# A change to a kernel

A Trainium2 kernel in raw Bass. Each change is traced through the code before it is run; then its result is given, and at the end why.

## The inputs

From the reference program:

~~~python
kernel_name = 'mk_gnn_preln_d2_gnn_r32_71ac7e'
~~~

The reference program's inputs, by name, type and shape:

~~~text
x: float32 [3125, 128]
src: int32 [53125]
dst: int32 [53125]
edge_attr_128: float32 [53125, 128]
L0_gnn_W1l: float32 [128, 128]
L0_gnn_b1: float32 [128]
L0_gnn_W1r: float32 [128, 128]
L0_gnn_W2l: float32 [128, 128]
L0_gnn_b2: float32 [128]
L0_gnn_W2r: float32 [128, 128]
L0_gnn_W3l: float32 [128, 128]
L0_gnn_b3: float32 [128]
L0_gnn_W3r: float32 [128, 128]
L1_gnn_We1: float32 [128, 128]
L1_gnn_be1: float32 [128]
L1_gnn_We2: float32 [128, 128]
L1_gnn_be2: float32 [128]
L1_gnn_Wu1: float32 [128, 128]
L1_gnn_bu1: float32 [128]
L1_gnn_Wu2: float32 [128, 128]
L1_gnn_bu2: float32 [128]
L1_gnn_eps: float32 [1]
~~~

## The kernel

This version passes the check below. Parts that the changes do not touch are left out, as marked.

~~~python
from contextlib import ExitStack
import numpy as np
import concourse.bass as bass
from concourse import mybir
ALU = mybir.AluOpType
ACT = mybir.ActivationFunctionType
AX = mybir.AxisListType
F32 = mybir.dt.float32
BF16 = mybir.dt.bfloat16
I32 = mybir.dt.int32
F16 = mybir.dt.float16
U8 = mybir.dt.uint8
F8 = mybir.dt.float8e4
P = 128
# ... lines 15 to 20 left out
SAGE = ("W1l", "W1r", "W2l", "W2r", "W3l", "W3r")
GINE = ("We1", "We2", "Wu1", "Wu2")
class Shapes:
    def __init__(self, n_nodes, n_edges):
        self.N, self.E = n_nodes, n_edges
        self.NP = 125
        self.NB = n_nodes // self.NP
# ... lines 28 to 34 left out
        self.NC = -(-self.NB // self.NBC)
# ... lines 36 to 48 left out
        self.W = max(hi - lo for lo, hi in self.window)
# ... lines 50 to 62 left out
    def cols(self, c):
        return c * self.NBC * self.NP, self.node_end[c]
# ... lines 65 to 80 left out
    def pieces(self, g):
        lo, hi = self.window[g]
        return [(c, max(lo, self.cols(c)[0]), min(hi, self.node_end[c])) for c in range(self.NC)
                if max(lo, self.cols(c)[0]) < min(hi, self.node_end[c])]
    def blocks(self, c):
        return range(c * self.NBC, min(self.NB, (c + 1) * self.NBC))
class Plan:
# ... lines 88 to 91 left out
    def __init__(self, s):
        self.GB = s.GB
        self.at = {}
        for c in range(s.NC):
            self.put("cent0", 8 + 2 * c, c)
            self.put("square0", 8 + 2 * c, c)
            self.put("var0", 10 + 2 * c, c)
# ... lines 99 to 109 left out
        self.units = {}
        ends = self.dense(s)
        for n, e in enumerate(ends):
            l, q = n // s.NC, n % s.NC
            if l == 0:
                counted = min(s.build_group[q] + (10 if q + 2 < s.NC else 7), s.GB + 4)
                self.put("count", counted, q)
                self.put("rcnt", self.dve(counted), q)
            agg = self.dve(e)
            self.put("agg", agg, n)
            o = agg + 2 if agg < s.GB else agg + 1
            if l == 0:
                self.put("mix", o, n)
            elif l + 1 < LAYERS:
                self.put("mix", e, n)
                self.put("join", e, n)
            else:
                o = e
                self.put("mix", e - 1, n)
                self.put("keep_own", e - 1, q)
            if l + 1 < LAYERS:
                self.put("relu", o, n)
                self.turn(o + 3 if o + 3 < s.GB else o + 1, n + s.NC)
            else:
                self.put("residual", o, q)
                self.put("cent", o + 1, q)
                self.put("square", o + 1, q)
                self.put("var", o + 2, q)
                self.put("std", o + 2, q)
                self.put("inv", o + 2, q)
# ... lines 140 to 153 stand in the diff
        return self.at.get((name, slot), [])
    def dve(self, slot):
        return min(slot + self.LEAD, max(slot, self.GB))
    def turn(self, slot, k):
        later = slot + 6 if slot < self.GB else slot
        self.put("turn", slot, k)
        self.put("high", slot, k)
        self.put("rest", self.dve(slot), k)
        self.put("mid", later, k)
        self.put("low", self.dve(later), k)
    def dense(self, s):
        ends, slot, budget = [], 0, 0.0
        for n in range(LAYERS * s.NC):
            lo, hi = s.cols(n % s.NC)
            cost = (hi - lo) / (s.NBC * s.NP)
            if n < s.NC:
                slot, budget = (slot, budget) if slot > s.build_group[n] + 1 else (s.build_group[n] + 2, 0.0)
            for b in range(s.NB):
                for i in range(self.PARTS):
                    while budget >= (self.RATE if slot < s.GB else self.AFTER):
                        budget -= self.RATE if slot < s.GB else self.AFTER
                        slot += 1
                    budget += cost
                    self.units.setdefault(slot, []).append((n, b, i))
            ends.append(slot)
        return ends
RING = 10
SB_RING = 5
PS_RING = 2
def carve(base, offset, dims, dt):
    size = {F32: 4, I32: 4, F16: 2, BF16: 2, U8: 1}[dt]
    n = size
    for d in dims:
        n *= d
    v = base[:, offset:offset + n]
    if dt != U8:
        v = v.bitcast(dt)
    if len(dims) == 2:
        v = v.rearrange("p (a b) -> p a b", b=dims[1])
    if len(dims) == 3:
        v = v.rearrange("p (a b c) -> p a b c", b=dims[1], c=dims[2])
    return v, offset + -(-n // 32) * 32
def fast_path(nc, s, t, table, counts, inv, outT, spill):
    plan = Plan(s)
    NC, NB, NP, EP, GB, NT, N = s.NC, s.NB, s.NP, s.EP, s.GB, s.NT, s.N
    T, G, W, FT = s.FTG, s.FG, s.W, s.FT
    U, KEPT = 5, 3
    EVEN = NP + NP % 2
    CALM = GB + 8
    KEYS = s.A_COLS + s.DW * NB - s.B_FROM
    CHUNK = s.NBC * NP
    HALF = 3 * s.NBC
    DIRECT = s.NC - 2
    HEAD = s.DT * s.NX
    EA, RW, ZS, PR, MS, OH, AG = 5, 6, 3, 3, 5, 5, 2
    AHEAD, OH_AHEAD = 2, 2
    SELECT = 12
    CENTRE = NP * NB // 2
# ... lines 212 to 217 stand in the diff
            k[name] = ctx.enter_context(nc.sbuf_tensor("f_" + name, shape, dt))
            return k[name]
        ps = ctx.enter_context(nc.psum_tensor("f_ps", [P, 8 * BANK], F32))
        ident, mean, cent = sb("ident", [P, P]), sb("mean", [P, P]), sb("cent", [P, P])
        weights = {n: sb(n, [P, D]) for n in SAGE + GINE}
        col = {n: sb(n, [P, 1]) for n in ("b1", "b2", "b3", "bu1", "bu2", "eps1", "epsln")}
        be1, unit = sb("be1", [P, D]), sb("unit", [P, 1])
        be2, be2rest, be2parts = sb("be2", [P, D]), sb("be2rest", [P, D]), sb("be2parts", [P, 3, D], BF16)
        ones = sb("ones", [P, P], BF16)
        src_idx = sb("src_idx", [P, NT], I32)
        table_idx = sb("table_idx", [P, FT], I32)
        group_ends = sb("group_ends", [1, 2, G], I32)
        first, last = sb("first", [1, NT], I32), sb("last", [1, NT], I32)
        key, low = sb("key", [P, NT]), sb("low", [P, NT])
        dst_abs = sb("dst_abs", [P, FT])
        next_key = sb("next_key", [P, NT], F16)
        iota = sb("iota", [P, CHUNK], F16)
        xT, hT, rcntT = sb("xT", [P, N]), sb("hT", [P, N]), sb("rcntT", [P, N])
        parts = sb("parts", [P, 2 * 3, NB, D], BF16)
        work = sb("work", [P, 2, CHUNK])
        rest = sb("rest", [P, 2, s.NBC * D])
        c25 = sb("c25", [P, N], U8)
        flag = sb("flag", [P, 4])
        adj = sb("adj", [P, NB, -(-(N + s.DW) // 4) * 4], U8)
        flat = adj[:, :, :].rearrange("p b n -> p (b n)")
        region = sb("region", [P, 19968], U8)[:, :]
        keys, o = carve(region, 0, (U, KEYS), F16)
        lows, o = carve(region, o, (U, s.DT, P), F16)
        nexts, o = carve(region, o, (s.DG, NB), F16)
        iota_i, _ = carve(region, 0, (CHUNK,), I32)
# ... lines 248 to 250 left out
        early = rcntT[:, :].bitcast(U8)
# ... lines 252 to 265 left out
        uT = rcntT
        x_rows = parts[:, 3:6, :, :].rearrange("p a b d -> p (a b d)")[:, 0:2 * NB * D].bitcast(F32).rearrange(
            "p (b d) -> p b d", d=D)
        spare = parts[:, 0:3, :, :].rearrange("p a b d -> p (a b d)")
        select = spare[:, 0:SELECT * T * P].rearrange("p (a n) -> p a n", n=T * P)
        src_rows = spare[:, SELECT * T * P:(SELECT + 4) * T * P].bitcast(I32).rearrange("p (a n) -> p a n", n=T * P)
        offset = spare[:, (SELECT + 4) * T * P:(SELECT + 6) * T * P].bitcast(F16).rearrange("p (a n) -> p a n", n=T * P)
        place_i, place = sb("place_i", [P, 1], I32), sb("place", [P, 1])
        std0, shift0 = sb("std0", [P, NB]), sb("shift0", [P, NB])
        cinv, rstd = sb("cinv", [P, NB]), sb("rstd", [P, NB])
        sem = semaphores(nc, ctx, "f_")
        idx_in, first_in, dst_in, small_in, sage_in, gine_in = (
            sem("idx_in"), sem("first_in"), sem("dst_in"), sem("small_in"), sem("sage_in"), sem("gine_in"))
        x_in, xT_in = [sem(f"x_in{i}") for i in range(2)], [sem(f"xT_in{i}") for i in range(2)]
        idx_rest, dst_rest, blank = sem("idx_rest"), sem("dst_rest"), sem("blank")
        made, eye, keyed = sem("made"), sem("eye"), sem("keyed")
        chain = sem("chain")
        onehots, nexts_in, summed, kept = sem("onehots"), sem("nexts_in"), sem("summed"), sem("kept")
        centred0, squared0, var0_ready, std0_ready, scaled0, normed0, hT_kept = (
            sem("centred0"), sem("squared0"), sem("var0_ready"), sem("std0_ready"), sem("scaled0"), sem("normed0"),
            sem("hT_kept"))
        centred, squared, var_ready, std_ready, inverted, normed = (
            sem("centred"), sem("squared"), sem("var_ready"), sem("std_ready"), sem("inverted"), sem("normed"))
        turned, high, rest_ready, mid, lowest = (sem("turned"), sem("high"), sem("rest_ready"), sem("mid"),
                                                 sem("lowest"))
        dense_done, agg_kept, mixed, active, x2_ready = (sem("dense_done"), sem("agg_kept"), sem("mixed"),
                                                         sem("active"), sem("x2_ready"))
        joined, own_kept = sem("joined"), sem("own_kept")
        count_out = sem("count_out")
        count_in = [sem(f"count_in{i}") for i in range(2)]
# ... lines 296 to 302 stand in the diff
        placed, offset_ready, select_ready, selected = (sem("placed"), sem("offset_ready"), sem("select_ready"),
                                                        sem("selected"))
        src_in = [sem(f"src_in{i}") for i in range(2)]
        ea_in = [sem(f"ea_in{i}") for i in range(EA)]
        gathered = [sem(f"gathered{i}") for i in range(RW)]
        z_ready, pre_ready, msg_ready = sem("z_ready"), sem("pre_ready"), sem("msg_ready")
        oh_ready, agg_done, taken = sem("oh_ready"), sem("agg_done"), sem("taken")
        node_mixed, node_summed, up_mixed, up_active, down_mixed, node_added, stored = (
            sem("node_mixed"), sem("node_summed"), sem("up_mixed"), sem("up_active"), sem("down_mixed"),
            sem("node_added"), sem("stored"))
        tile_in, dst_tile_in, abs_ready = sem("tile_in"), sem("dst_tile_in"), sem("abs_ready")
        order_in, checked, flagged, be2_ready = sem("order_in"), sem("checked"), sem("flagged"), sem("be2_ready")
        cleared, repeats = sem("cleared"), sem("repeats")
        def build_ps(g):
            return (g % KEPT) * BANK
        def dense_ps(n):
            return (3 + n % 2) * BANK
        O_PS, T_PS, COUNT_PS = 5 * BANK, 6 * BANK, 7 * BANK
        CENT_PS, VAR_PS = 7 * BANK, 6 * BANK
        VAR0_PS, MEAN0_PS = 5 * BANK, 5 * BANK + 2 * s.NBC * s.NC
        def cent0_ps(c):
            return (3 + c % 2) * BANK
        def rows_ps(q):
            return (q % 2) * BANK
        def width(c):
            lo, hi = s.cols(c)
            return hi - lo
        def at(a, c):
            lo, hi = s.cols(c)
            return a[:, lo:hi]
        def h_rows(c):
            b = s.blocks(c)
            return x_rows[0:NP, b[0]:b[-1] + 1, :].rearrange("p b d -> p (b d)")
        def columns(a, c):
            b = s.blocks(c)
            return a[0:NP, b[0]:b[-1] + 1]
        def in_nodes(a, c):
            lo, hi = s.cols(c)
            return a[lo:hi]
        def part(l, i, c):
            b = s.blocks(c)
            return parts[0:NP, (l % 2) * 3 + i, b[0]:b[-1] + 1, :].rearrange("p b d -> p (b d)")
        def rest_rows(j):
            return rest[0:NP, j % 2, 0:len(s.blocks(j % NC)) * D]
        def t_rows(c):
            return ps[0:NP, T_PS:T_PS + len(s.blocks(c)) * D]
# ... lines 349 to 356 left out
        def agg_ps(c, lo, hi):
            o = (ZS + 1 + c % AG) * BANK - s.cols(c)[0]
            return ps[:, o + lo:o + hi]
# ... lines 360 to 362 left out
        def grow_rows(c):
            return grows[0:NP, c % 2, 0:len(s.blocks(c)) * D]
        def rest3_rows(c):
            return rest[0:NP, c % 2, 0:len(s.blocks(c)) * D]
        def src_columns(i):
            g = s.picked[i]
            return t["src_row"][s.tile(g) * P:s.tile(g + 1) * P].partition_broadcast(P)
# ... lines 370 to 373 left out
        def _(sp):
            sp.dma_start(src_idx[0:EP, 0:HEAD], t["src_pt"][:, 0:HEAD]).then_inc(idx_in, 16)
            for i in range(2):
                sp.dma_start(firsts[0:EP, i, 0:HEAD], t["firsts"][i * NT:i * NT + HEAD].partition_broadcast(EP)
# ... lines 378 to 381 left out
            for i in range(2):
                sp.dma_start(firsts[0:EP, i, HEAD:NT],
                             t["firsts"][i * NT + HEAD:(i + 1) * NT].partition_broadcast(EP)).then_inc(dst_rest, 16)
# ... lines 385 to 388 left out
            sp.dma_start(xT[:, HALF * NP:N], t["xT"][:, HALF * NP:N]).then_inc(xT_in[1], 16)
            sp.dma_start(x_rows[0:NP, 0:HALF, :], t["x"][0:HALF * NP, :].rearrange("(b p) d -> p b d", p=NP)
                         ).then_inc(x_in[0], 16)
            sp.dma_start(x_rows[0:NP, HALF:NB, :], t["x"][HALF * NP:N, :].rearrange("(b p) d -> p b d", p=NP)
# ... lines 393 to 398 left out
            sp.dma_start(col["eps1"][:, :], t["L1_gnn_eps"].partition_broadcast(P)).then_inc(small_in, 16)
            sp.dma_start(be1[:, :], t["L1_gnn_be1"].partition_broadcast(P)).then_inc(small_in, 16)
            sp.dma_start(be2[:, :], t["L1_gnn_be2"].partition_broadcast(P)).then_inc(small_in, 16)
# ... lines 402 to 406 left out
            sp.wait_ge(blank, 1)
            for q in range(NC):
                lo, hi = s.cols(q)
                sp.wait_ge(kept, s.build_group[q] + 1)
                sp.dma_start(counts[:, lo:hi].rearrange("(a b) n -> a b n", a=1),
                             adj[P - 1:P, :, lo:hi]).then_inc(count_out, 16)
                sp.wait_ge(count_out, 16 * (q + 1))
                sp.dma_start(c25[0:NB, lo:hi], counts[:, lo:hi]).then_inc(count_in[q % 2], 16)
                if q >= DIRECT:
                    continue
                sp.wait_ge(rcnt_ready, q + 1)
                sp.dma_start(in_nodes(inv, q).rearrange("(b p) -> p b", p=NP), columns(cinv, q),
                             allow_slow_non_contiguous=True).then_inc(inv_out, 16)
                sp.wait_ge(inv_out, 16 * (q + 1))
                sp.dma_start(at(rcntT, q), in_nodes(inv, q).partition_broadcast(P)).then_inc(rcnt_in[q % 2], 16)
            sp.dma_start(table_idx[:, :], t["src_tiles"]).then_inc(tile_in, 16)
            sp.dma_start(group_ends[:, :, :].rearrange("a b g -> a (b g)"), t["group_ends"]).then_inc(tile_in, 16)
            sp.wait_ge(summed, GB)
            for g in range(EA):
                sp.dma_start(ea[:, g, 0:s.tiles(g) * P], edge_columns(g)).then_inc(ea_in[g], 16)
            for c in range(NC):
                b = s.blocks(c)
                if c == NC - 1:
                    sp.wait_ge(dense_done, LAYERS * NC)
                    for i in range(2):
                        sp.dma_start(src_rows[:, i, :], src_columns(i)).then_inc(src_in[i], 16)
                    sp.dma_start(dst_tile[:, :], t["dst_tiles"]).then_inc(dst_tile_in, 16)
                sp.wait_ge(rows_kept, c + 1)
# ... lines 435 to 445 stand in the diff
                if EA <= g < G:
                    sp.wait_ge(z_ready, g - EA + 1)
                    sp.dma_start(ea[:, g % EA, 0:s.tiles(g) * P], edge_columns(g)).then_inc(ea_in[g % EA], 16)
                if g in s.picked and s.picked.index(g) + 2 < len(s.picked):
                    i = s.picked.index(g) + 2
                    sp.wait_ge(offset_ready, i - 1)
                    sp.dma_start(src_rows[:, i % 2, :], src_columns(i)).then_inc(src_in[i % 2], 16)
                for c in node_due(g, STORE):
                    sp.wait_ge(node_added, c + 1)
                    sp.dma_start(at(outT, c), at(xT, c)).then_inc(stored, 16)
            sp.wait_ge(stored, 16 * NC)
        @block.gpsimd
        def _(pool):
            pool.iota(iota_i[:, :], pattern=[[1, CHUNK]], base=0, channel_multiplier=0).then_inc(chain, 1)
            pool.memset(ident[:, :], 0.0).then_inc(chain, 1)
            pool.memset(mean[:, :], 1.0 / D).then_inc(chain, 1)
            pool.wait_ge(chain, 3)
            pool.tensor_copy(iota[:, :], iota_i[:, :]).then_inc(made, 1)
            pool.affine_select(out=ident[:, :], in_=ident[:, :], compare_op=ALU.not_equal, fill=1.0, base=0,
                               pattern=[[-1, P]], channel_multiplier=1).then_inc(eye, 1)
            pool.memset(unit[:, :], 1.0)
            pool.iota(place_i[:, :], pattern=[[0, 1]], base=CENTRE, channel_multiplier=1).then_inc(placed, 1)
            pool.wait_ge(placed, 1)
            pool.tensor_copy(place[:, :], place_i[:, :]).then_inc(placed, 1)
            pool.memset(col["epsln"][:, :], EPS_LN).then_inc(eye, 1)
            pool.wait_ge(made, 1)
            pool.memset(lows[:, :, :, EVEN:P - 1], 0.0).then_inc(made, 1)
            pool.memset(lows[:, :, :, P - 1:P], 1.0).then_inc(made, 1)
            pool.wait_ge(eye, 2)
            pool.tensor_tensor(cent[:, :], ident[:, :], mean[:, :], ALU.subtract).then_inc(eye, 1)
            pool.memset(ones[:, :], 1.0).then_inc(eye, 1)
# ... lines 477 to 499 left out
        def _(dve):
# ... lines 501 to 554 left out
            def invert(c):
                dve.wait_ge(std_ready, c + 1)
                dve.reciprocal(columns(rstd, c), columns(rstd, c)).then_inc(inverted, 1)
            def normalise0(c):
                for b in s.blocks(c):
# ... lines 560 to 582 left out
            def reciprocal_counts(q):
                if q < DIRECT:
                    inverse, sums = columns(cinv, q), columns(ps[:, COUNT_PS:COUNT_PS + NB], q)
                else:
                    inverse, sums = at(rcntT, q), ps[:, COUNT_PS:COUNT_PS + width(q)]
# ... lines 588 to 591 left out
            def mean_rows(i):
# ... lines 593 to 603 left out
                dve.tensor_tensor(work[:, i % 2, 0:width(c)], ps[:, dense_ps(i):dense_ps(i) + width(c)], at(rcntT, c),
                                  ALU.mult).then_inc(agg_kept, 1)
            def join_own(i):
                c = i % NC
                dve.wait_ge(agg_kept, i + 1)
# ... lines 609 to 611 left out
            def keep_own(c):
                if c == 0:
                    dve.wait_ge(small_in, 16 * 9)
                    dve.wait_ge(xT_in[0], 16)
                    dve.wait_ge(xT_in[1], 16)
                dve.wait_ge(mixed, 2 * NC + c + 1)
                dve.scalar_tensor_tensor(out=at(xT, c), in0=ps[:, O_PS:O_PS + width(c)], scalar=col["b3"][:, 0:1],
                                         in1=at(xT, c), op0=ALU.add, op1=ALU.add).then_inc(own_kept, 1)
            def add_residual(c):
                i = 2 * NC + c
                dve.wait_ge(agg_kept, i + 1)
                dve.wait_ge(own_kept, c + 1)
                dve.tensor_tensor(at(xT, c), at(xT, c), work[:, i % 2, 0:width(c)], ALU.add).then_inc(x2_ready, 1)
            def keep_rows(c):
                dve.wait_ge(rows_mixed, c + 1)
                dve.wait_ge(inverted, c + 1)
                if c >= 2:
                    dve.wait_ge(rows_out[c % 2], 16 * (c // 2))
                    dve.wait_ge(rest3, c - 1)
                for i, b in enumerate(s.blocks(c)):
                    ins = dve.scalar_tensor_tensor(
                        out=grows[0:NP, c % 2, i * D:(i + 1) * D],
                        in0=ps[0:NP, rows_ps(c) + i * D:rows_ps(c) + (i + 1) * D], scalar=rstd[0:NP, b:b + 1],
                        in1=be1[0:NP, :], op0=ALU.mult, op1=ALU.add)
                ins.then_inc(rows_kept, 1)
            def check_repeats():
                dve.memset(flag[:, :], 0.0).then_inc(cleared, 1)
                dve.wait_ge(cleared, 1)
                dve.wait_ge(count_in[0], 16 * ((NC + 1) // 2))
                dve.wait_ge(count_in[1], 16 * (NC // 2))
# ... lines 642 to 649 stand in the diff
                dve.wait_ge(small_in, 16 * 9)
                dve.tensor_scalar(col["eps1"][:, :], col["eps1"][:, :], 1.0, None, ALU.add).then_inc(be2_ready, 1)
                dve.tensor_scalar(be2[:, :], be2[:, :], 1.0 / UNIT, None, ALU.mult).then_inc(be2_ready, 1)
                dve.wait_ge(be2_ready, 2)
                dve.tensor_copy(be2parts[:, 0, :], be2[:, :]).then_inc(be2_ready, 1)
                dve.wait_ge(be2_ready, 3)
                dve.tensor_tensor(be2rest[:, :], be2[:, :], be2parts[:, 0, :], ALU.subtract).then_inc(be2_ready, 1)
                dve.wait_ge(be2_ready, 4)
# ... lines 658 to 664 stand in the diff
            for slot in range(plan.slots):
                for i in plan.due("nexts", slot):
                    next_onehots(i)
                if slot < GB:
                    key_onehots(slot)
                if slot == 4:
                    dve.wait_ge(idx_rest, 16)
                    edge_keys(HEAD, NT)
                for _ in plan.due("inv0", slot):
                    invert0()
                for c in plan.due("norm0", slot):
                    normalise0(c)
                for j in plan.due("rest", slot):
                    split_rest(j)
                for j in plan.due("low", slot):
                    split_low(j)
                for q in plan.due("rcnt", slot):
                    reciprocal_counts(q)
                for i in plan.due("agg", slot):
                    mean_rows(i)
                for i in plan.due("join", slot):
                    join_own(i)
                for c in plan.due("keep_own", slot):
                    keep_own(c)
                for c in plan.due("residual", slot):
                    add_residual(c)
                for c in plan.due("inv", slot):
                    invert(c)
                for c in plan.due("rows_add", slot):
# ... lines 694 to 697 left out
                for c in plan.due("scale", slot):
                    node_scale(c)
            def window_onehots(g):
                lo, hi = s.window[g]
                if g >= OH:
                    dve.wait_ge(agg_done, g - OH + 1)
                for j in range(s.tiles(g)):
                    ins = dve.tensor_scalar(onehot[:, g % OH, j, 0:hi - lo], iota[:, 0:hi - lo], float(lo),
# ... lines 706 to 724 left out
            def node_sum(c):
                dve.wait_ge(node_mixed, c + 1)
                dve.wait_ge(h_scaled, c + 1)
                dve.tensor_tensor(at(uT, c), at(uT, c), node_ps(c, 0), ALU.add).then_inc(node_summed, 1)
            def node_add(c):
                dve.wait_ge(down_mixed, c + 1)
                dve.scalar_tensor_tensor(out=at(xT, c), in0=node_ps(c, 0), scalar=col["bu2"][:, 0:1], in1=at(xT, c),
# ... lines 732 to 742 left out
            small = [(0, 0.0, ALU.is_gt), (NT - 1, float(N - s.DW), ALU.is_lt)]
# ... lines 744 to 758 left out
                dve.wait_ge(tile_in, 32)
                over(bound[0:1, 0, :], s.MARGIN, group_ends[0:1, 0, :])
                over(group_ends[0:1, 1, :], 0.0, bound[0:1, 1, :])
                for i, limit, op in small:
                    dve.tensor_scalar(more(1), F[:, i:i + 1], limit, None, op).then_inc(checked, 1)
            def join_checks():
                dve.wait_ge(checked, 8 + len(small))
                dve.wait_ge(cleared, 1)
                dve.tensor_reduce(flag[0:1, 0:1], viol[0:1, 0:n_at[0]], AX.X, ALU.max).then_inc(flagged, 1)
            def check_order():
                dve.wait_ge(order_in, 32)
                dve.tensor_tensor(order_gt[0:EP, :], order[0:EP, 0, :], order[0:EP, 1, :], ALU.is_gt
                                  ).then_inc(flagged, 1)
            def join_order():
                dve.wait_ge(flagged, 4)
                dve.tensor_reduce(flag[0:EP, 1:2], order_gt[0:EP, :], AX.X, ALU.max).then_inc(flagged, 1)
            def join_all():
                dve.wait_ge(flagged, 5)
                dve.wait_ge(repeats, 2)
                dve.tensor_reduce(flag[:, 3:4], flag[:, 0:3], AX.X, ALU.max).then_inc(flagged, 1)
            def keep_flag():
                dve.wait_ge(flagged, 7)
                dve.tensor_scalar(spill[0:1, 0:1], ps[0:1, 7 * BANK:7 * BANK + 1], 0.5, None,
                                  ALU.is_gt).then_inc(flagged, 1)
            for i, b in s.selections(0):
                select_sources(i, b)
            dve.wait_ge(dst_tile_in, 16)
            dve.tensor_copy(dst_abs[:, :], dst_tile[:, :]).then_inc(abs_ready, 1)
# ... lines 787 to 794 stand in the diff
                for c in node_due(g, SUM):
                    node_sum(c)
                for c in node_due(g, ADD):
                    node_add(c)
                if g < G:
                    if g + OH_AHEAD < G:
                        window_onehots(g + OH_AHEAD)
                    if g not in s.picked:
                        r, w = s.by_rows(g), s.tiles(g) * D
                        dve.wait_ge(z_ready, g + 1)
                        dve.wait_ge(gathered[r % RW], 16 * sum(s.tiles(s.of_ordinal(q)) for q in range(r % RW, r + 1, RW)))
                        if r >= PR:
                            dve.wait_ge(msg_ready, s.of_ordinal(r - PR) + 1)
                        dve.tensor_tensor(pre[:, r % PR, 0:w], z_group(g), rows[:, r % RW, 0:w],
                                          ALU.add).then_inc(pre_ready, 1)
                    for i, b in s.selections(g + 1):
                        select_sources(i, b)
                if g == 0:
                    check_tiles()
                if g == 1:
                    check_steps()
                if g == 2:
                    check_windows()
                if g == 4:
                    join_checks()
                if g == 8:
                    check_order()
                if g == 9:
                    join_order()
                if g == 10:
                    join_all()
            dve.wait_ge(flagged, 8)
        @block.scalar
        def _(act):
            act.wait_ge(first_in, 16)
            act.wait_ge(eye, 4)
            def keep_block(g):
                tt = g * s.DT
                base = act.value_load(first[0:1, tt:tt + 1], min_val=0, max_val=N - 1)
# ... lines 834 to 849 left out
            def square(c):
# ... lines 851 to 855 left out
                act.activation(at(hT, c), o, ACT.Relu).then_inc(normed, 1)
            def root(c):
                act.wait_ge(var_ready, c + 1)
                act.activation(columns(rstd, c), columns(ps[:, VAR_PS:VAR_PS + NB], c), ACT.Sqrt,
# ... lines 860 to 877 left out
            def keep_turned(c):
                nb = len(s.blocks(c))
                act.wait_ge(turned, c + 1)
                act.activation(at(hT, c).rearrange("f (b p) -> f b p", p=NP),
                               ps[:, T_PS:T_PS + nb * D].rearrange("f (b p) -> f b p", p=D)[:, :, 0:NP], ACT.Relu
                               ).then_inc(hT_kept, 1)
            def activate(i):
# ... lines 885 to 893 left out
                act.activation(at(hT, c), sums, ACT.Relu, bias=col[f"b{l + 1}"][:, 0:1]).then_inc(active, 1)
            for slot in range(plan.slots):
                if slot < GB:
                    keep_block(slot)
                for _ in plan.due("std0", slot):
                    root0()
                for c in plan.due("square0", slot):
                    square0(c)
                for c in plan.due("square", slot):
                    square(c)
                for c in plan.due("std", slot):
                    root(c)
                for i in plan.due("relu", slot):
                    activate(i)
                for j in plan.due("high", slot):
                    split_high(j)
                for j in plan.due("mid", slot):
                    split_mid(j)
                for c in plan.due("keep", slot):
                    keep_turned(c)
                for c in plan.due("split", slot):
                    act.wait_ge(rows_kept, c + 1)
                    act.copy(part(1, 0, c), grow_rows(c)).then_inc(high3, 1)
            for g in range(END):
                for c in node_due(g, TAKE):
# ... lines 919 to 921 left out
                    act.copy(aT[:, c % 2, 0:width(c)], agg_ps(c, *s.cols(c))).then_inc(taken, 1)
                for c in node_due(g, ACTIVE):
                    act.wait_ge(up_mixed, c + 1)
                    act.activation(at(hT, c), node_ps(c, 1), ACT.Gelu, bias=col["bu1"][:, 0:1]).then_inc(up_active, 1)
# ... lines 926 to 938 left out
        def _(pe):
# ... lines 940 to 957 left out
            def centre0(c):
                if c == 0:
                    pe.wait_ge(xT_in[0], 16)
                if s.blocks(c)[-1] >= HALF > s.blocks(c)[-1] - s.NBC:
# ... lines 962 to 964 left out
                pe.matmul(ps[:, cent0_ps(c):cent0_ps(c) + width(c)], cent[:, :], at(xT, c), start=True, stop=True
                          ).then_inc(centred0, 1)
                for b in s.blocks(c):
                    pe.matmul(ps[0:NP, MEAN0_PS + b:MEAN0_PS + b + 1], xT[:, b * NP:(b + 1) * NP], mean[:, 0:1],
                              start=True, stop=True)
            def variance0(c):
                lo, hi = s.cols(c)
                pe.wait_ge(squared0, c + 1)
                for b in s.blocks(c):
                    ins = pe.matmul(ps[0:NP, VAR0_PS + b:VAR0_PS + b + 1], work[:, c % 2, b * NP - lo:(b + 1) * NP - lo],
                                    mean[:, 0:1], start=True, stop=True)
                ins.then_inc(var0_ready, 1)
            def centre(c):
# ... lines 978 to 980 left out
                pe.matmul(ps[:, CENT_PS:CENT_PS + width(c)], cent[:, :], at(xT, c), start=True, stop=True
                          ).then_inc(centred, 1)
            def variance(c):
                lo, hi = s.cols(c)
                pe.wait_ge(squared, c + 1)
                for b in s.blocks(c):
                    ins = pe.matmul(ps[0:NP, VAR_PS + b:VAR_PS + b + 1], late[:, c % 2, b * NP - lo:(b + 1) * NP - lo],
                                    mean[:, 0:1], start=True, stop=True)
                ins.then_inc(var_ready, 1)
            def turn(j):
# ... lines 991 to 999 left out
                for i, b in enumerate(s.blocks(c)):
# ... lines 1001 to 1007 left out
            def count(q):
                lo, hi = s.cols(q)
                pe.wait_ge(count_in[q % 2], 16 * (q // 2 + 1))
                if q >= DIRECT:
                    pe.wait_ge(clipped, q)
                    pe.matmul(ps[:, COUNT_PS:COUNT_PS + width(q)], ones[:, :], c25[:, lo:hi].bitcast(F8), start=True,
                              stop=True).then_inc(counted, 1)
                    return
                for b in s.blocks(q):
                    ins = pe.matmul(ps[0:NP, COUNT_PS + b:COUNT_PS + b + 1], c25[:, b * NP:(b + 1) * NP].bitcast(F8),
                                    ones[:, 0:1], start=True, stop=True)
                ins.then_inc(counted, 1)
            def mix_layer(i):
# ... lines 1021 to 1032 left out
                if l == 0:
                    pe.wait_ge(agg_kept, i + 1)
                    pe.matmul(o, weights["W1l"][:, :], work[:, i % 2, 0:width(c)], start=True, stop=False)
                else:
                    pe.wait_ge(active, (l - 1) * NC + c + 1)
                pe.matmul(o, weights[f"W{l + 1}r"][:, :], at(hT, c), start=l > 0, stop=True).then_inc(mixed, 1)
            def mix_rows(c):
                pe.wait_ge(normed, c + 1)
                if c == 0:
                    pe.wait_ge(gine_in, 16 * len(GINE))
                    pe.wait_ge(kept, GB)
                if c >= 2:
                    pe.wait_ge(rows_kept, c - 1)
                for i, b in enumerate(s.blocks(c)):
                    o = rows_ps(c) + i * D
                    ins = pe.matmul(ps[0:NP, o:o + D], hT[:, b * NP:(b + 1) * NP], weights["We1"][:, :], start=True,
                                    stop=True)
                ins.then_inc(rows_mixed, 1)
            def dense_unit(i, b, p):
                l, c = i // NC, i % NC
                lo, hi = s.cols(c)
                if b == 0 and p == 0:
                    if i < NC:
                        pe.wait_ge(kept, s.build_group[c] + 1)
                    if i >= 2:
                        pe.wait_ge(agg_kept, i - 1)
                if c == 0 and b % s.NBC == 0 and p == 0:
                    pe.wait_ge(lowest, l * NC + b // s.NBC + 1)
                ins = pe.matmul(ps[:, dense_ps(i):dense_ps(i) + width(c)], parts[0:NP, (l % 2) * 3 + p, b, :],
                                adj[0:NP, b, lo:hi].bitcast(F8), start=b == 0 and p == 0,
# ... lines 1063 to 1077 stand in the diff
                    centre0(c)
                for c in plan.due("var0", slot):
                    variance0(c)
                for c in plan.due("cent", slot):
                    centre(c)
                for c in plan.due("var", slot):
                    variance(c)
                for q in plan.due("count", slot):
                    count(q)
                for i in plan.due("mix", slot):
                    mix_layer(i)
                for j in plan.due("turn", slot):
                    turn(j)
                for c in plan.due("rows", slot):
                    mix_rows(c)
            def mix(g):
                pe.wait_ge(ea_in[g % EA], 16 * (g // EA + 1))
                r, held = s.by_rows(g), g in s.picked
                if not held and r >= ZS:
                    pe.wait_ge(pre_ready, r - ZS + 1)
                else:
                    pe.wait_ge(rows_kept, NC)
                for j in range(s.tiles(g)):
                    ins = pe.matmul(z_ps(g, j), ea[:, g % EA, j * P:(j + 1) * P], weights["We1"][:, :],
                                    start=not held, stop=not held, skip_group_check=held)
                ins.then_inc(z_ready, 1)
            def take_sources(i, b):
                u, g = i * NB + b, s.picked[i]
# ... lines 1106 to 1119 left out
            def node_mix(c):
                lo, hi = s.cols(c)
# ... lines 1122 to 1128 left out
                pe.matmul(node_ps(c, 0), weights["We2"][:, :], aT[:, c % 2, 0:hi - lo], start=True, stop=False)
                for i in range(3):
                    ins = pe.matmul(node_ps(c, 0), be2parts[:, i, :], c25[:, lo:hi].bitcast(F8), start=False,
                                    stop=i == 2)
                ins.then_inc(node_mixed, 1)
            def node_up(c):
                pe.wait_ge(node_summed, c + 1)
                pe.matmul(node_ps(c, 1), weights["Wu1"][:, :], at(uT, c), start=True, stop=True).then_inc(up_mixed, 1)
            def node_down(c):
                pe.wait_ge(up_active, c + 1)
                pe.matmul(node_ps(c, 0), weights["Wu2"][:, :], at(hT, c), start=True, stop=True).then_inc(down_mixed, 1)
            for g in range(AHEAD):
                mix(g)
            for g in range(END):
# ... lines 1143 to 1156 left out
                if g < G:
                    pe.wait_ge(oh_ready, g + 1)
                    pe.wait_ge(msg_ready, g + 1)
                    for c, lo, hi in s.pieces(g):
                        at_lo = lo - s.window[g][0]
# ... lines 1162 to 1164 left out
                        for j in range(s.tiles(g)):
                            ins = pe.matmul(agg_ps(c, lo, hi), msg[:, g % MS, j * D:(j + 1) * D],
                                            onehot[:, g % OH, j, at_lo:at_lo + hi - lo], start=opens and j == 0,
# ... lines 1168 to 1171 left out
    def sem(name):
        taken.append(nc.alloc_semaphore(prefix + name))
        return taken[-1]
# ... lines 1175 to 1179 left out
def chunk(s, c):
    return min(BANK, s.N - c * BANK)
def layer_norm(nc, s, k, name):
    with ExitStack() as ctx:
        st = ctx.enter_context(nc.sbuf_tensor(name + "_st", [P, 4, s.NB], F32))
        sq = ctx.enter_context(nc.sbuf_tensor(name + "_sq", [P, s.NB, D], F32))
        sem = semaphores(nc, ctx, name)
# ... lines 1187 to 1194 left out
        def _(dve):
# ... lines 1196 to 1211 left out
        def _(act):
            act.wait_ge(dn, 6)
            act.activation(st[0:s.NP, 0, :], st[0:s.NP, 3, :], ACT.Sqrt).then_inc(rt, 1)
def turn_rows(nc, s, k, table, weight, name):
    with ExitStack() as ctx:
        sem = semaphores(nc, ctx, name)
# ... lines 1218 to 1223 left out
        def _(pe):
# ... lines 1225 to 1229 left out
            if weight:
                for b in range(s.NB):
# ... lines 1232 to 1237 left out
                    ins = pe.matmul(o, k["ones"][0:1, 0:s.NP], k["be1"][0:1, :], start=False, stop=True)
# ... lines 1239 to 1241 left out
        def _(dve):
# ... lines 1243 to 1256 left out
        def _(sp):
# ... lines 1258 to 1263 left out
def zero_sums(nc, s, k, n):
    with ExitStack() as ctx:
        block = ctx.enter_context(nc.Block())
        @block.tensor
        def _(pe):
# ... lines 1269 to 1271 left out
def take_sums(nc, s, k, first, n):
    with ExitStack() as ctx:
        block = ctx.enter_context(nc.Block())
        @block.vector
        def _(dve):
# ... lines 1277 to 1290 left out
def edge_pass(nc, s, t, k, table, kind, chunks, name):
# ... lines 1292 to 1298 left out
    with ExitStack() as ctx:
        def sb(n, shape, dt=F32):
            return ctx.enter_context(nc.sbuf_tensor(name + n, shape, dt))
        sem = semaphores(nc, ctx, name)
# ... lines 1303 to 1318 left out
        if kind != "count":
            @block.gpsimd
            def _(pool):
# ... lines 1322 to 1329 left out
        if gine:
            @block.sync
            def _(sp):
# ... lines 1333 to 1341 left out
        def _(dve):
# ... lines 1343 to 1367 left out
        if gine:
            @block.scalar
            def _(act):
# ... lines 1371 to 1378 left out
        def _(pe):
# ... lines 1380 to 1389 left out
            def step(i, j):
# ... lines 1391 to 1402 left out
                else:
                    message = k["ones"][0:s.EP, :]
# ... lines 1405 to 1412 left out
def take_counts(nc, s, k):
    with ExitStack() as ctx:
# ... lines 1415 to 1417 left out
        def _(dve):
            dve.tensor_copy(k["cnt1"][0:1, :], k["aT"][0:1, 0:s.N]).then_inc(done, 1)
            dve.wait_ge(done, 1)
            dve.tensor_scalar(k["aT"][:, 0:s.N], k["aT"][:, 0:s.N], 1.0, None, ALU.max).then_inc(done, 1)
            dve.wait_ge(done, 2)
            dve.reciprocal(k["rcntT"][:, :], k["aT"][:, 0:s.N]).then_inc(done, 1)
            dve.wait_ge(done, 3)
def sage_nodes(nc, s, k, table, layer):
    last = layer == 3
    with ExitStack() as ctx:
        sem = semaphores(nc, ctx, f"nodes{layer}_")
# ... lines 1429 to 1433 left out
        def cols(name, c):
            return k[name][:, c * BANK:c * BANK + chunk(s, c)]
        @block.vector
        def _(dve):
            for c in range(s.CH):
                dve.tensor_tensor(cols("aT", c), cols("aT", c), cols("rcntT", c), ALU.mult).then_inc(mean_ready, 1)
# ... lines 1440 to 1445 left out
        def _(pe):
            for c in range(s.CH):
                pe.wait_ge(mean_ready, c + 1)
                pe.matmul(cols("ps", c), k[f"W{layer}l"][:, :], cols("aT", c), start=True, stop=False)
                pe.matmul(cols("ps", c), k[f"W{layer}r"][:, :], cols("hT", c), start=False, stop=True).then_inc(mixed, 1)
# ... lines 1451 to 1456 left out
        def _(act):
            for c in range(s.CH):
                act.wait_ge(mixed, c + 1)
                act.activation(cols("hT", c), cols("ps", c), ACT.Identity if last else ACT.Relu,
                               bias=k[f"b{layer}c"][:, 0:1]).then_inc(new_ready, 1)
        if not last:
            @block.sync
            def _(sp):
# ... lines 1465 to 1467 left out
def residual(nc, s, k):
    with ExitStack() as ctx:
        block = ctx.enter_context(nc.Block())
        @block.vector
        def _(dve):
            dve.tensor_tensor(k["x"][0:s.NP, :], k["x"][0:s.NP, :], k["hn"][0:s.NP, :], ALU.add)
def gine_nodes(nc, s, k, outT):
    with ExitStack() as ctx:
        sem = semaphores(nc, ctx, "gine_nodes_")
# ... lines 1477 to 1482 left out
        def cols(name, c):
            return k[name][:, c * BANK:c * BANK + chunk(s, c)]
        @block.vector
        def _(dve):
            for c in range(s.CH):
                dve.wait_ge(msg_mixed, c + 1)
                dve.scalar_tensor_tensor(out=cols("rcntT", c), in0=cols("hT", c), scalar=k["eps1"][:, 0:1],
                                         in1=cols("ps", c), op0=ALU.mult, op1=ALU.add).then_inc(u_ready, 1)
# ... lines 1491 to 1502 left out
        def _(pe):
            for c in range(s.CH):
                pe.matmul(cols("ps", c), k["We2"][:, :], cols("aT", c), start=True, stop=False)
                pe.matmul(cols("ps", c), k["be2"][0:1, :], k["cnt1"][0:1, c * BANK:c * BANK + chunk(s, c)],
                          start=False, stop=True).then_inc(msg_mixed, 1)
            for c in range(s.CH):
                pe.wait_ge(u_ready, c + 1)
                pe.matmul(cols("ps", c), k["Wu1"][:, :], cols("rcntT", c), start=True, stop=True).then_inc(v_mixed, 1)
            pe.wait_ge(v_ready, s.CH)
            for q in range(nq):
                for b in range(q * per, min(s.NB, (q + 1) * per)):
                    o = k["ps"][0:s.NP, b * D:(b + 1) * D]
                    pe.matmul(o, k["hT"][:, b * s.NP:(b + 1) * s.NP], k["Wu2"][:, :], start=True, stop=False)
                    ins = pe.matmul(o, k["ones"][0:1, 0:s.NP], k["bu2"][0:1, :], start=False, stop=True)
# ... lines 1517 to 1524 left out
        def _(act):
            for c in range(s.CH):
                act.wait_ge(v_mixed, c + 1)
                act.activation(cols("hT", c), cols("ps", c), ACT.Gelu, bias=k["bu1"][:, 0:1]).then_inc(v_ready, 1)
        @block.sync
        def _(sp):
            sp.wait_ge(out_ready, nq)
            sp.dma_start(outT, k["aT"][:, 0:s.N]).then_inc(stored, 16)
            sp.wait_ge(stored, 16)
def load_general(nc, s, t, k):
    names = ([(n, "L0_gnn_" + n + "T") for n in SAGE] + [(n, "L1_gnn_" + n) for n in GINE])
    with ExitStack() as ctx:
        sem = semaphores(nc, ctx)
        loaded, made, ready = sem("general_loaded"), sem("general_made"), sem("general_ready")
        iota_i = ctx.enter_context(nc.sbuf_tensor("iota_i2", [P, BANK], I32))
# ... lines 1540 to 1542 left out
        def _(sp):
# ... lines 1544 to 1546 left out
            sp.dma_start(k["eps1"][:, :], t["L1_gnn_eps"].partition_broadcast(P)).then_inc(loaded, 16)
# ... lines 1548 to 1558 left out
        def _(pool):
            pool.iota(iota_i[:, :], pattern=[[1, BANK]], base=0, channel_multiplier=0).then_inc(made, 1)
            pool.memset(k["zeros"][:, :], 0.0)
            pool.memset(k["ones"][:, :], 1.0)
# ... lines 1563 to 1568 left out
        def _(dve):
# ... lines 1570 to 1573 left out
def general_path(nc, s, t, table, outT):
    with ExitStack() as ctx:
# ... lines 1576 to 1579 left out
        k["ps"] = ctx.enter_context(nc.psum_tensor("ps", [P, 8 * BANK], F32))
        tensors(ident=([P, P], F32), hn=([P, s.NB * D], F32), eps1=([P, 1], F32), ones=([P, P], F32),
                src_idx=([P, s.NT + RING], I32), dst_abs=([P, s.NT], F32), iota=([P, BANK], F32),
                zeros=([P, BANK], BF16), cnt1=([1, s.N], F32), hT=([P, s.N], F32), aT=([P, s.N], F32),
                rcntT=([P, s.N], F32), x=([P, s.NB * D], F32), **{n: ([P, D], F32) for n in SAGE + GINE},
# ... lines 1585 to 1605 left out
def gnn_kernel(nc, t, outT):
    s = Shapes(t["x"].shape[0], t["src_pt"].shape[0] * t["src_pt"].shape[1])
    table = nc.dram_tensor("table", (s.N, D), F32, kind="Internal").ap()
    counts = nc.dram_tensor("counts", (s.NB, s.N), U8, kind="Internal").ap()
    inv = nc.dram_tensor("inv", (s.N,), F32, kind="Internal").ap()
    engines = (nc.sync, nc.gpsimd, nc.scalar, nc.vector, nc.tensor)
    with ExitStack() as ctx:
        spill = ctx.enter_context(nc.sbuf_tensor("spill", [1, 1], I32))
        fast_path(nc, s, t, table, counts, inv, outT, spill)
# ... lines 1615 to 1655 left out
~~~

## The check

Each version is built for the chip and then run in the instruction-level simulator with its race detector on. The run must end, and the outputs must be finite and agree with the reference within bounds. A version can fail by a data race, a semaphore race, a deadlock, NaN or inf, wrong values, a read of memory that it has not written, or a refusal by the build. The simulator fills memory that was never written with NaN and refuses most reads of bytes that still belong to an earlier tile. The race detector takes semaphore waits and drains, with what follows from them, as order. Queue order serves between TensorE's matmuls and transposes, except in the row-tile case below; on another engine it does not order a compute instruction's write after an earlier compute instruction's read, whatever the distance. It also counts as data races, when nothing orders them, two engines on one PSUM bank and 32-partition quadrant, reads included; two matmuls from different row tiles of one tiling mode into one bank and quadrant; and two Pool instructions in which different Q7 cores both read or both write the same 16 partitions, the cores being counted from each operand's start partition. A wait on an engine's compute instruction covers its earlier compute instructions. Most reads of SBUF or PSUM bytes last written under another tensor's name are refused, padding included.

## Change 1, to the kernel above

~~~diff
--- before.py
+++ after.py
@@ -140,14 +140,11 @@
                 self.put("rows", o + 2, q)
                 self.put("rows_add", o + 2, q)
                 self.put("split", o + 2, q)
-                if 0 < q < s.NC - 1:
+                if 0 < q < s.NC - 2:
                     self.put("scale", o + 2, q - 1)
         self.slots = 1 + max(slot for _, slot in self.at)
         for g in range(0, s.GB, s.NX):
             self.put("nexts", max(0, g - 6), g // s.NX)
-    def calm(self, slot):
-        stats = [t for name, t in self.at if name in ("cent0", "var0")]
-        return slot < min(stats) or max(stats) < slot < min(self.units)
     def put(self, name, slot, i):
         self.at.setdefault((name, slot), []).append(i)
     def due(self, name, slot):
@@ -212,6 +209,7 @@
     TAKE, MIX, SUM, UP, ACTIVE, DOWN, ADD, STORE = 1, 2, 3, 3, 3, 4, 5, 9
     END = G + STORE + 1
     FLAG, KEEP = 12, 13
+    EARLY = s.NC - 3
     with ExitStack() as ctx:
         k = {}
         def sb(name, shape, dt=F32):
@@ -296,7 +294,7 @@
         counted, clipped, rcnt_ready, inv_out = sem("counted"), sem("clipped"), sem("rcnt_ready"), sem("inv_out")
         rcnt_in = [sem(f"rcnt_in{i}") for i in range(2)]
         rstd_out, h_scaled = sem("rstd_out"), sem("h_scaled")
-        rstd_in = [sem(f"rstd_in{i}") for i in range(2)]
+        rstd_in, rstd_end = [sem(f"rstd_in{i}") for i in range(2)], sem("rstd_end")
         rows_mixed, rows_kept = sem("rows_mixed"), sem("rows_kept")
         rows_out = [sem(f"rows_out{i}") for i in range(2)]
         high3, rest3, mid3, lowest3 = sem("high3"), sem("rest3"), sem("mid3"), sem("lowest3")
@@ -435,11 +433,17 @@
                 sp.dma_start(table[b[0] * NP:(b[-1] + 1) * NP, :].rearrange("(b p) d -> p b d", p=NP),
                              grows[0:NP, c % 2, 0:len(b) * D].rearrange("p (b d) -> p b d", d=D)
                              ).then_inc(rows_out[c % 2], 16)
-                sp.wait_ge(agg_kept, 2 * NC + c + 1)
-                sp.dma_start(in_nodes(inv, c).rearrange("(b p) -> p b", p=NP), columns(rstd, c),
-                             allow_slow_non_contiguous=True).then_inc(rstd_out, 16)
-                sp.wait_ge(rstd_out, 16 * (c + 1))
-                sp.dma_start(at(rcntT, c), in_nodes(inv, c).partition_broadcast(P)).then_inc(rstd_in[c % 2], 16)
+                if c < EARLY:
+                    sp.wait_ge(agg_kept, 2 * NC + c + 1)
+                    sp.dma_start(in_nodes(inv, c).rearrange("(b p) -> p b", p=NP), columns(rstd, c),
+                                 allow_slow_non_contiguous=True).then_inc(rstd_out, 16)
+                    sp.wait_ge(rstd_out, 16 * (c + 1))
+                    sp.dma_start(at(rcntT, c), in_nodes(inv, c).partition_broadcast(P)).then_inc(rstd_in[c % 2], 16)
+            lo, b = s.cols(EARLY)[0], s.blocks(EARLY)[0]
+            sp.dma_start(inv[lo:N].rearrange("(b p) -> p b", p=NP), rstd[0:NP, b:NB],
+                         allow_slow_non_contiguous=True).then_inc(rstd_out, 16)
+            sp.wait_ge(rstd_out, 16 * (EARLY + 1))
+            sp.dma_start(rcntT[:, lo:N], inv[lo:N].partition_broadcast(P)).then_inc(rstd_end, 16)
             sp.dma_start(order[0:EP, 0, :], t["dst_rows"]).then_inc(order_in, 16)
             sp.dma_start(order[0:EP, 1, :], t["dst_next"]).then_inc(order_in, 16)
             for g in range(END):
@@ -642,8 +646,12 @@
                 dve.tensor_reduce(flag[0:NB, 2:3], c25[0:NB, :], AX.X, ALU.max).then_inc(repeats, 1)
                 dve.wait_ge(repeats, 1)
                 dve.tensor_scalar(flag[0:NB, 2:3], flag[0:NB, 2:3], 15.5, None, ALU.is_gt).then_inc(repeats, 1)
+            dve.memset(c25[:, :], 0).then_inc(blank, 1)
             def node_scale(c):
-                dve.wait_ge(rstd_in[c % 2], 16 * (c // 2 + 1))
+                if c < EARLY:
+                    dve.wait_ge(rstd_in[c % 2], 16 * (c // 2 + 1))
+                else:
+                    dve.wait_ge(rstd_end, 16)
                 dve.scalar_tensor_tensor(out=at(uT, c), in0=at(hT, c), scalar=col["eps1"][:, 0:1], in1=at(rcntT, c),
                                          op0=ALU.mult, op1=ALU.mult).then_inc(h_scaled, 1)
             def split_be2():
@@ -658,7 +666,6 @@
                 dve.tensor_copy(be2parts[:, 1, :], be2rest[:, :]).then_inc(be2_ready, 1)
                 dve.wait_ge(be2_ready, 5)
                 dve.tensor_tensor(be2parts[:, 2, :], be2rest[:, :], be2parts[:, 1, :], ALU.subtract).then_inc(be2_ready, 1)
-            dve.memset(c25[:, :], 0).then_inc(blank, 1)
             dve.wait_ge(idx_in, 16)
             edge_keys(0, HEAD)
             dve.wait_ge(made, 3)
@@ -787,8 +794,6 @@
             dve.wait_ge(abs_ready, 1)
             for g in range(OH_AHEAD):
                 window_onehots(g)
-            for c in range(NC - 2, NC):
-                node_scale(c)
             for g in range(END):
                 if g == KEEP:
                     keep_flag()
@@ -1063,15 +1068,9 @@
                                 stop=b == NB - 1 and p == 2)
                 if b == NB - 1 and p == 2:
                     ins.then_inc(dense_done, 1)
-            def keep_busy(n):
-                for _ in range(n):
-                    pe.matmul(ps[:, dense_ps(1):dense_ps(1) + P], ones[:, :], ones[:, :], start=True, stop=True)
-            keep_busy(48)
             for slot in range(plan.slots):
                 if slot < GB:
                     sum_group(slot)
-                if plan.calm(slot):
-                    keep_busy(5)
                 for i, b, p in plan.units.get(slot, []):
                     dense_unit(i, b, p)
                 for c in plan.due("cent0", slot):
~~~

### Trace

1. Hunks in order.
 - `Plan`: "scale" is put for `0 < q < s.NC - 2` instead of `s.NC - 1`; `calm` is removed.
 - Constants: `EARLY = s.NC - 3`.
 - Semaphores: `rstd_end` is added.
 - SP: the per-chunk copy of `rstd` to `inv` and back to `rcntT` runs only for `c < EARLY`. One pair of DMAs covers columns from `s.cols(EARLY)[0]` to N, signalling `rstd_out` and `rstd_end`.
 - DVE: `memset(c25)` moves above some function definitions; `node_scale` waits on `rstd_end` for `c >= EARLY`.
 - DVE: the loop `for c in range(NC - 2, NC): node_scale(c)` is removed.
 - PE: `keep_busy` and its calls are removed (bank 4, `ones`).

2. `memset(c25)`. Does its place in the DVE stream change? Between the old and new places stand only `def node_scale` and `def split_be2`, which issue nothing until called. The stream still has the memset before `dve.wait_ge(idx_in, 16)`, and `blank` still gets its 1. The order is identical.

3. `keep_busy`. The removed matmuls wrote `dense_ps(1)`, which is (3+1) = bank 4, with `start=True, stop=True`, and read `ones`. They carried no wait and no increment. Bank 4 is next used by `cent0_ps(1)` and `dense_unit`, whose first matmul has `start=b == 0 and p == 0`, so nothing relied on the bits that they left. The only printed caller of `plan.calm` is removed with them. Only timing changes here.

4. New DMA out of `rstd`. Who writes columns from block `b` to `NB`, and is that complete? `invert(c)` writes `rstd` and increments `inverted`; `keep_rows(c)` has `dve.wait_ge(inverted, c + 1)` and then increments `rows_kept`. SP has passed `sp.wait_ge(rows_kept, c + 1)` with c = NC-1, hence `rows_kept >= NC`. All inversions are done. The destination view `inv[lo:N]` with `(b p) -> p b` has NP by NB-b elements, the same as `rstd[0:NP, b:NB]`.

5. The same DMA writes `inv[lo:N]`. Chunk NC-3 of `inv` was read earlier by the count DMA for q = NC-3 (`q < DIRECT` = NC-2). Its completion goes to `rcnt_in`. The wait on it lies in left-out lines of `mean_rows`, and the passing version's own ordering went through `agg_kept`. The removed wait is `agg_kept >= 2*NC + c + 1`. Does another wait supply it? `add_residual(c)` has `dve.wait_ge(agg_kept, i + 1)` with i = 2*NC+c, and it feeds `x2_ready`, the centring, variance, inversion and `keep_rows(c)`. On DVE, `keep_rows(NC-1)` is issued after `add_residual(NC-1)`, and so after `agg_kept >= 3*NC`. The wait on `rows_kept >= NC` therefore covers what the removed waits gave.

6. The DMA into `rcntT[:, lo:N]`. Earlier readers include the `mean_rows` multiplications with `at(rcntT, c)`; by step 5 all 3*NC of them are complete. `node_scale` for c < EARLY writes `uT` (the same tensor) only in columns below `lo`. No overlap arises.

7. `rstd_out` count. The loop gives 16 for each of c = 0..EARLY-1, so 16*EARLY; the joint DMA brings 16*(EARLY+1), and the wait asks for exactly that. For `rstd_in`, c = 0 waits for 16 on index 0, c = 1 for 16 on index 1, c = 2 for 32 on index 0; each has its own DMA while c < EARLY. `rstd_end` gets 16 once, and its wait asks for 16. Each DMA waits before the dependent one starts, as the Trainium skill page "DMA: Bandwidth & Descriptors" asks of a DMA that reads another's output.

8. Calls of `node_scale`, run by hand. Before the change: the plan gives q = 1..NC-2, so chunks 0..NC-3; the loop gives NC-2 and NC-1; in all NC increments of `h_scaled`. After: the plan gives q = 1..NC-3, so chunks 0..NC-4, which is NC-3 calls. With NC = 6 as an illustration, q = 1, 2, 3 yields chunks 0, 1, 2. Chunks 3, 4, 5 must come from somewhere else.

9. Is there another caller? The slot loop has `for c in plan.due("scale", slot): node_scale(c)`. After it comes the `selections(0)` loop, `dst_abs`, the `OH_AHEAD` windows, and then directly `for g in range(END):`. The diff shows the first lines of that body: `if g == KEEP: keep_flag()`. The print continues with `node_sum`, `node_add`, window one-hots, the `pre` addition, `select_sources` and the checks, to `dve.wait_ge(flagged, 8)`. No `node_scale` stands there. The bodies of `window_onehots` and `select_sources` are partly left out, but they are unchanged, and the earlier count of NC was already complete without them. The new branch `else: dve.wait_ge(rstd_end, 16)` is thus never reached by any printed call.

10. Who needs the missing increments? `node_sum(c)` has `dve.wait_ge(node_mixed, c + 1)` and `dve.wait_ge(h_scaled, c + 1)`. For c = NC-4 it needs NC-3 and passes. For c = NC-3 it needs NC-2, while `h_scaled` stands at NC-3 (with NC = 6: needs 4, has 3). The only increment of `h_scaled` printed is in `node_scale`. The wait can never be met.

11. Could `node_sum(NC-3)` be skipped? The body of `node_due` is left out, but SP ends with `sp.wait_ge(stored, 16 * NC)`, which needs NC stores; each one waits for `node_added >= c + 1`, and `node_add(c)` comes after the up and down mixes fed by `node_summed`. `node_up(c)` on PE waits for `node_summed >= c + 1`. All NC sums must therefore run, or SP stops anyway. Either way a wait is unmet.

12. What follows: DVE stops at `h_scaled`; `node_summed` stays at NC-3; PE stops at `node_up(NC-3)`; ACT lacks `up_mixed`; SP waits on `node_added`. These engines cannot get past those waits.

13. Does something fail before that? The plan's own calls for c < EARLY: at q's slot `rows_add` runs `keep_rows(q)` before `scale` runs q-1. SP's chunk q-1 needs `rows_kept >= q` and `agg_kept`, already given. No cycle. NC must exceed 3 for this shape, since `HALF = 3 * s.NBC` splits the blocks with blocks left above it; `EARLY` is then positive. No new operand is illegal: a DRAM-to-SBUF broadcast and an SBUF-to-DRAM copy of the kinds already in use.

14. Weighing: the joint DMA pair, the riskiest new access, is closed by `rows_kept >= NC`. The missing `node_scale` calls for the last three chunks leave `h_scaled` three short on every schedule. Forecast: the run should stop with DVE waiting on `h_scaled` in `node_sum(NC-3)`, a deadlock.

Verdict before the run: it deadlocks (chance of passing: 3 in 100).

### Result

The version deadlocked.

~~~text
DeadlockException: Deadlock detected!
simulate(): machine quiescent with 46 timeline(s) still parked — deadlock:
  core 0 I-1537: parked on SemWait { wait: SyncWait { sync_type: semaphore, id: 186, ant_name: Some("f_pre_ready"), wait_mode: sem_ge_imm, wait_value: Some(76), wait_reg: None }, receive_overhead_ns: 8 }
  core 0 I-17004: parked on SemWait { wait: SyncWait { sync_type: semaphore, id: 192, ant_name: Some("f_node_summed"), wait_mode: sem_ge_imm, wait_value: Some(5), wait_reg: None }, receive_overhead_ns: 29 }
~~~

## Trying a fix

Step 10 found it. PE's `f_node_summed` wait for 5 is `node_up(4)`, where NC - 3 = 4, so NC is 7; `h_scaled` stops at 4. The printed message omits DVE's wait; `f_pre_ready` at 76 likely follows. The repair must supply `node_scale` for EARLY to NC - 1.

~~~diff
--- before.py
+++ after.py
@@ -795,4 +795,6 @@
             for g in range(OH_AHEAD):
                 window_onehots(g)
+            for c in range(EARLY, NC):
+                node_scale(c)
             for g in range(END):
                 if g == KEEP:
~~~

The plan scales chunks 0 to EARLY - 1 and the new loop the last three, so `h_scaled` reaches NC in chunk order. `rstd_end` depends on `rows_kept` reaching NC, which DVE gives before this loop, so no cycle arises. The joint DMA pair is now consumed for the first time; its range covers the three chunks, and one wait for 16 matches its one increment. A race in left-out accesses to `inv` or `rcntT` remains the smaller risk. Chance of passing: 91 in 100.

The patched version passed the check.

The pass confirms that the three missing `node_scale` calls were the fault, and the joint DMA pair passed the detector with its data in use; the patched version was not run on a chip. The patch cures the fault and keeps every hunk except the bare removal of the loop. DVE waits for `rstd_end` before group 0, at the place where the kernel before the change waited on `rstd_in` for the last two chunks. The calls could perhaps also stand inside `for g in range(END):`, ahead of `node_sum`.

## Why change 1 failed

The rule comes from the code: a `wait_ge` above the total of increments never passes. In the kernel before the change the plan covered chunks 0 to NC-3 and the removed loop the last two, so `h_scaled` reached NC. A chip would hang too (not run); the Trainium skill page "Debugging Trainium Hangs" names unsatisfiable semaphore waits as a usual cause.

The trace in hindsight. Steps 8 to 10 decided it. The value NC = 6 was marked as an illustration; the message implies 7, if its `f_node_summed` wait is that of `node_up(NC-3)`. Step 12's "PE stops at `node_up(NC-3)`" fits the message: only PE is printed waiting on `node_summed`, though NC itself was read from that wait. Its "ACT lacks `up_mixed`" stands: PE holds the `node_summed` wait, and the `pre_ready` wait belongs to another engine, likely Pool.

Step 5 rested in part on left-out lines of `mean_rows`. The patched version keeps the joint DMA pair and waits on `rstd_end`, so the doubts of steps 4 to 7 about ordering are settled for the check, with nothing settled for a chip.

To carry over. When calls are moved between a plan and explicit loops, list the chunk indices that every remaining call site covers, and compare the total of semaphore increments with the highest wait.
